# A change to a kernel

A Trainium2 kernel in raw Bass. Each change is traced through the code before it is run; then its result is given, and at the end why.

## The inputs

From the reference program:

~~~python
kernel_name = 'mk_flamingo_gated_d2_seqx_r8_cdb7c4'
~~~

The reference program's inputs, by name, type and shape:

~~~text
x: float32 [64, 128, 128]
ctx_1024: float32 [64, 120, 128]
mask_BxS2_if1: int32 [64, 120]
g_xattn: float32 [2]
g_ffn: float32 [2]
L0_xattn_ln_gamma: float32 [128]
L0_xattn_ln_beta: float32 [128]
L0_xattn_W_in: float32 [128, 1024]
L0_xattn_W_out: float32 [1024, 128]
L0_xattn_b_out: float32 [128]
L0_ffn_Wg_s: float32 [256, 128]
L0_ffn_Wu_s: float32 [256, 128]
L0_ffn_Wd_s: float32 [128, 256]
L0_ffn_Wg: float32 [8, 256, 128]
L0_ffn_Wu: float32 [8, 256, 128]
L0_ffn_Wd: float32 [8, 128, 256]
L0_ffn_Wr: float32 [8, 128]
L0_ffn_rb: float32 [8]
L1_xattn_Wq: float32 [128, 1024]
L1_xattn_bq: float32 [1024]
L1_xattn_Wk: float32 [128, 1024]
L1_xattn_bk: float32 [1024]
L1_xattn_Wv: float32 [128, 1024]
L1_xattn_bv: float32 [1024]
L1_xattn_Wo: float32 [1024, 128]
L1_xattn_bo: float32 [128]
L1_ffn_gate_w: float32 [8, 128]
L1_ffn_correction_bias: float32 [8]
L1_ffn_Wg: float32 [8, 128, 64]
L1_ffn_Wu: float32 [8, 128, 64]
L1_ffn_Wd: float32 [8, 64, 128]
L1_ffn_Wg_s: float32 [128, 64]
L1_ffn_Wu_s: float32 [128, 64]
L1_ffn_Wd_s: float32 [64, 128]
~~~

## The kernel

This version passes the check below. Parts that the changes do not touch are left out, as marked.

~~~python
from contextlib import ExitStack
import concourse.bass as bass
from concourse import mybir
F32 = mybir.dt.float32
F32R = mybir.dt.float32r
I32 = mybir.dt.int32
ALU = mybir.AluOpType
ACT = mybir.ActivationFunctionType
AX_X = mybir.AxisListType.X
B, S, D = 64, 128, 128
SC = 120
H, DH = 16, 64
HD = H * DH
MT = HD // 128
NB = 4
G = B // NB
T = NB * S
TC = NB * SC
E = 8
I0 = 256
U0 = E + 1
U1 = E // 2 + 1
# ... lines 23 to 28 left out
HB = 4
BLK = NB * H // HB
A_BANKS, D_BANKS = 4, 3
RING = 4
D_HALVES = 6
A_JOBS = {"L0A": 2 + MT, "KT": 2 * NB, "L1": 2 + 2 * MT + BLK + 2 * NB - D_HALVES, "R1": 1, "F0": 1 + 2 * U0,
          "F0K": 1 + 2 * U0 + 2 * NB, "F1": U1}
D_JOBS = {"L0A": 2 * NB, "Q": 1, "L0B": BLK + 2 * NB, "L1": 2 * NB + BLK + D_HALVES, "R1": 1, "F0": 2 * U0 + U0,
          "F0K": 2 * U0 + U0, "F1": U1 + 2 * (U1 - 1) + 1}
M_JOBS = {"L0A": 2, "L0B": 1, "L1": 1, "F0": 1, "F0K": 1}
LN1 = {"stat": NB, "aggr": NB, "rstd": 2}
RAISED = {
    "N": {"stat": 2 * NB, "aggr": 2 * NB, "rstd": 9, "xn0": 2 * NB, "x_in": 16, "c_in": 16},
    "L0A": {"vsq": NB, "kn2": NB, "qsq": MT, "qsq_used": MT - 1, "nrm": 8, "logs": 2, "hi": 2, "lo": 2},
    "KT": {"vs": NB},
    "Q": {"scr": 16, "xb": 1},
# ... lines 45 to 51 stand in the diff
for _s in RAISED:
    RAISED[_s] = RAISED[_s] | {"a_full": A_JOBS.get(_s, 0), "a_done": A_JOBS.get(_s, 0),
                               "d_full": D_JOBS.get(_s, 0), "d_done": D_JOBS.get(_s, 0),
                               "m_full": M_JOBS.get(_s, 0), "m_done": M_JOBS.get(_s, 0)}
FIRST = [("N", 0), ("L0A", 0), ("KT", 0), ("Q", 0), ("N", 1), ("L0B", 0), ("L0A", 1), ("F0K", 0), ("Q", 1)]
LOOP = [("N", 2), ("L0B", 1), ("L1", 0), ("L0A", 2), ("R1", 0), ("F0K", 1), ("Q", 2), ("F1", 0)]
LAST = [("L0B", 1), ("L1", 0), ("R1", 0), ("F0", 1), ("F1", 0), ("L1", 1), ("R1", 1), ("F1", 1)]
# ... lines 59 to 61 left out
class At:
# ... lines 63 to 72 left out
    def bank(self, done, banks, k):
        return (raised(self.section[:self.index], done) + k) % banks
# ... lines 75 to 86 left out
def run_stages(eng, programs):
    for n, (stage, d) in enumerate(FIRST):
        programs.get(stage, nothing)(d, At(FIRST, n, 0))
    with eng.Fori(0, TRIPS) as t:
        for n, (stage, d) in enumerate(LOOP):
            programs.get(stage, nothing)(t + d, At(LOOP, n, t))
    for n, (stage, d) in enumerate(LAST):
# ... lines 94 to 100 left out
def g0_job(with_kt, u, half=0):
    return 1 + 2 * u + half + (min(u, 2 * NB) if with_kt else 0)
# ... lines 103 to 119 left out
def u0_job(u, half):
    return half if u == 0 else 2 + 3 * (u - 1) + half
def y0_job(u):
    return 3 * u + 4 if u < U0 - 1 else 3 * u + 2
def u1_job(u):
    return (0, 1)[u] if u < 2 else 3 * u - 3
def y1_job(u, part=0):
    if u == 0:
        return 2
    return (3 * u + 1 if u < U1 - 1 else 3 * u) + part
def flamingo_kernel(nc, x, ctx_in, mask, g_xattn, g_ffn, ln_gamma, ln_beta, w_in, w_out, b_out,
                    w0g, w0u, w0d, w0r, r0b, wq, bq, wk, bk, wv, bv, wo, bo,
                    w1r, c1b, w1g, w1u, w1d, w1gs, w1us, w1ds, out, scratch):
    with ExitStack() as ctx:
        def sb(name, shape, dt=F32):
            return ctx.enter_context(nc.sbuf_tensor(name, shape, dt))
        def sem(name):
            return ctx.enter_context(nc.semaphore(name))
        win_hi, win_lo = sb("win_hi", [128, HD], F32R), sb("win_lo", [128, HD], F32R)
        wout_sb = sb("wout_sb", [128, MT, D])
        wq_hi, wq_lo = sb("wq_hi", [128, HD], F32R), sb("wq_lo", [128, HD], F32R)
        wk_hi, wk_lo = sb("wk_hi", [128, HD], F32R), sb("wk_lo", [128, HD], F32R)
        wv_hi, wv_lo = sb("wv_hi", [128, HD], F32R), sb("wv_lo", [128, HD], F32R)
        wo_sb = sb("wo_sb", [128, MT, D])
# ... lines 144 to 151 stand in the diff
        r0b_sb = sb("r0b_sb", [128, E])
        c1b_sb = sb("c1b_sb", [128, E])
        bq_sb = sb("bq_sb", [128, MT])
        bk_sb = sb("bk_sb", [128, MT])
# ... lines 156 to 165 left out
        before = sb("before", [128, E, E])
# ... lines 167 to 172 left out
        mask_in = sb("mask_in", [128, TC], I32)
# ... lines 174 to 177 left out
        stats = sb("stats", [128, 5 * NB, 6])
        mv = sb("mv", [128, 5 * NB, 2])
        rst = sb("rst", [128, 10, NB])
        held = sb("held", [128, 1])
# ... lines 182 to 190 stand in the diff
        n2 = sb("n2", [128, 2, NB * H])
        lg2 = sb("lg2", [128, 2, NB * H])
        rn0 = sb("rn0", [128, 2, NB * H])
        nw = sb("nw", [128, 2, NB * H])
# ... lines 195 to 199 left out
        er = sb("er", [128, RING, HB * S])
        pT_hid = sb("pT_hid", [128, RING * HB * S])
        pT = pT_hid[0:SC, :].rearrange("p (r h q) -> p r h q", r=RING, h=HB)
        hid = pT_hid[:].rearrange("p (u r t) -> p u r t", u=2, r=2)
        hsum = er[0:H, 0, :]
        ab = sb("ab", [128, 2, NB, S])
        oT = sb("oT", [128, 2, NB, S])
        qsq = [oT[:].rearrange("p a b q -> p a (b q)")[:, k, :] for k in range(2)] + [er[:, 2, :], er[:, 3, :]]
# ... lines 208 to 213 stand in the diff
        rrc = sb("rrc", [128, RING, HB])
        sg = oT[:].rearrange("p a b q -> p a (b q)")
        lgt = sb("lgt", [128, NB, E])
        gth = sb("gth", [128, NB, E])
# ... lines 218 to 236 left out
        w_proj = sem("w_proj")
        w_attn0 = sem("w_attn0")
        w_small = sem("w_small")
        w_ffn0 = sem("w_ffn0")
        w_attn1 = sem("w_attn1")
        w_ffn1 = sem("w_ffn1")
        const = sem("const")
        w_hi, w_lo = sem("w_hi"), sem("w_lo")
        hi_ready, lo_ready = sem("hi_ready"), sem("lo_ready")
# ... lines 246 to 249 left out
        a_full, a_done = sem("a_full"), sem("a_done")
        d_full, d_done = sem("d_full"), sem("d_done")
# ... lines 252 to 257 left out
        qsq_ready, qsq_used = sem("qsq_ready"), sem("qsq_used")
# ... lines 259 to 265 left out
        route, gate_ready, route1, gate1_ready = sem("route"), sem("gate_ready"), sem("route1"), sem("gate1_ready")
# ... lines 267 to 272 left out
        SMALL = [(gamma_sb[:], ln_gamma.rearrange("(p a) -> p a", a=1)), (beta_sb[:], ln_beta.rearrange("(p a) -> p a", a=1)),
                 (gates_in[:, 0:2], g_xattn.rearrange("(a n) -> a n", a=1).broadcast_to([128, 2])),
                 (gates_in[:, 2:4], g_ffn.rearrange("(a n) -> a n", a=1).broadcast_to([128, 2])),
                 (bias0_sb[:], b_out.rearrange("(a n) -> a n", a=1).broadcast_to([128, D])),
                 (bias1_sb[:], bo.rearrange("(a n) -> a n", a=1).broadcast_to([128, D])),
                 (r0b_sb[:], r0b.rearrange("(a n) -> a n", a=1).broadcast_to([128, E])),
                 (c1b_sb[:], c1b.rearrange("(a n) -> a n", a=1).broadcast_to([128, E])),
# ... lines 280 to 291 stand in the diff
                sp.dma_start(x_in[:], x_g[g]).then_inc(x_loaded, 16)
                sp.dma_start(c_in[:], c_g[g]).then_inc(c_loaded, 16)
            def load_logs(g, n):
                sp.dma_start(er[0:SC, n % RING, :].rearrange("p (h q) -> p h q", h=HB),
                             scratch[g, n * HB:(n + 1) * HB, :].unsqueeze(0)
                             .broadcast_to([SC, HB, S])).then_inc(zq_loaded[n % RING], 16)
            def s_l0a(g, at):
# ... lines 299 to 314 stand in the diff
            def s_q(g, at):
                sp.wait_ge(d_done, at("d_done", 1))
                sp.dma_start(scratch[g], qrowT[:]).then_inc(scr_written, 16)
                sp.wait_ge(scr_written, at("scr", 16))
                for n in range(RING):
                    load_logs(g, n)
            def s_l0b(g, at):
                for k in range(2 * NB):
                    if k >= 2:
                        sp.wait_ge(d_done, at("d_done", av_job(k - 2) + 1))
                    rows = scratch[g, NB * H + k * 8:NB * H + k * 8 + 8, :].rearrange("(m r) q -> r m q", r=2)
                    for p in range(2):
                        sp.dma_start(ab[64 * p:64 * p + 64, k % 2, :, :],
                                     rows[p].unsqueeze(0).broadcast_to([64, NB, S])).then_inc(ab_loaded[k % 2], 16)
                    for n in (2 * k + RING, 2 * k + RING + 1):
                        if n < BLK:
                            sp.wait_ge(d_done, at("d_done", s_job(n - RING) + 1))
                            load_logs(g, n)
            def s_f0(g, at):
                if at.section is not FIRST:
                    sp.wait_ge(mask_ready, at("mask"))
                    sp.wait_ge(a_done, at("a_done"))
                sp.dma_start(c_raw[:], c_g[g]).then_inc(craw_loaded, 16)
                sp.dma_start(mask_in[:], mask_g[g].rearrange("(a n) -> a n", a=1).broadcast_to([128, TC])).then_inc(mask_loaded, 16)
            def s_f1(g, at):
                sp.wait_ge(d_done, at("d_done", D_JOBS["F1"]))
                sp.dma_start(out_g[g], x3[:]).then_inc(out_written, 16)
            run_stages(sp, {"N": s_n, "L0A": s_l0a, "Q": s_q, "L0B": s_l0b, "F0": s_f0, "F0K": s_f0, "F1": s_f1})
            sp.wait_ge(out_written, 16 * G + 16)
            sp.wait_ge(scr_written, 16 * G)
        N_CONST = 16
        @block.gpsimd
        def _(pool):
# ... lines 348 to 368 left out
            def rstd_of(at, k, n, src, dst, parts=128):
                pool.tensor_tensor(rst[0:parts, dst, :], src, eps4[0:parts, :], ALU.add).then_inc(rstd, 1)
                pool.wait_ge(rstd, at("rstd", k + 1))
                pool.tensor_tensor(rst[0:parts, dst, :], rst[0:parts, dst, :], minus_half[0:parts, :], ALU.pow).then_inc(rstd, 1)
# ... lines 373 to 391 left out
            def p_l0a(g, at):
                for m in range(MT):
                    pool.wait_ge(a_done, at("a_done", 2 + m + 1))
# ... lines 395 to 397 left out
            def scale_values(at, job_of):
                pool.wait_ge(nrm, at("nrm"))
                for b in range(NB):
                    pool.wait_ge(a_full, at("a_full", job_of(2 * b + 1) + 1))
# ... lines 402 to 412 left out
            def p_l0b(g, at):
                pool.wait_ge(nrm, at("nrm"))
                for n in range(BLK):
# ... lines 416 to 418 left out
                    blk = er[0:SC, n % RING, :].rearrange("p (h q) -> p h q", h=HB)
                    pool.tensor_tensor(blk, blk, zk[:, n * HB:(n + 1) * HB].unsqueeze(2).broadcast_to([SC, HB, S]),
                                       ALU.add).then_inc(zadd, 1)
                p_ln(at, 5)
            def p_l1(g, at):
# ... lines 424 to 426 left out
                for n in range(BLK):
                    blk = er[:, n % RING, 0:HB * SC].rearrange("p (h k) -> p h k", h=HB)
# ... lines 429 to 434 left out
                    scale_values(at, kt_job)
                p_ln(at, 7)
            run_stages(pool, {"N": p_n, "L0A": p_l0a, "KT": p_kt, "Q": p_q, "L0B": p_l0b, "L1": p_l1, "F0": p_f0, "F0K": p_f0})
        @block.scalar
# ... lines 439 to 452 stand in the diff
                nc.scalar.activation(whole, src, func, **norm).then_inc(a_done, 1)
            def a_l0a(g, at):
                for k in range(2):
                    inputs(at, k, bias=beta_sb[:, 0:1], scale=gamma_sb[:, 0:1])
# ... lines 457 to 461 left out
                for m in range(MT):
                    nc.scalar.activation(qT[:, m, :], bank(at, 2 + m), ACT.Copy).then_inc(a_done, 1)
# ... lines 464 to 466 left out
            def keys(at, job, j):
                b, t0 = j // 2, 4 * (j % 2)
                src = bank(at, job)[:, 0:4 * SC].rearrange("p (t k) -> p t k", t=4)
                nc.scalar.activation(kz[0:64, b, t0:t0 + 4, 0, :], src[0:64], ACT.Copy)
                nc.scalar.activation(kz[64:128, b, t0:t0 + 4, 1, :], src[64:128], ACT.Copy).then_inc(a_done, 1)
# ... lines 472 to 480 left out
            def a_l0b(g, at):
                for n in range(BLK):
                    act.wait_ge(zadd, at("zadd", n + 1))
                    nc.scalar.activation(er[0:SC, n % RING, :], er[0:SC, n % RING, :], ACT.Tanh).then_inc(tanh_ready, 1)
            def a_l1(g, at):
                act.wait_ge(w_small, N_SMALL)
# ... lines 487 to 490 left out
                for m in range(MT):
                    nc.scalar.activation(qT[:, m, :], bank(at, 2 + 2 * m), ACT.Identity,
                                         bias=bq_sb[:, m:m + 1]).then_inc(a_done, 1)
                    src = bank(at, 3 + 2 * m)[:, 0:TC].rearrange("p (b k) -> p b k", b=NB)
                    nc.scalar.activation(kz[0:64, :, m, 0, :], src[0:64], ACT.Identity, bias=bk_sb[0:64, m:m + 1])
                    nc.scalar.activation(kz[64:128, :, m, 1, :], src[64:128], ACT.Identity,
                                         bias=bk_sb[64:128, m:m + 1]).then_inc(a_done, 1)
                for s in range(BLK + AV_LAG):
                    if 1 <= s <= BLK:
                        n = s - 1
                        act.wait_ge(rmax, at("rmax", 2 * n + 2))
                        for i in range(HB):
                            row = er[:, n % RING, i * SC:(i + 1) * SC]
# ... lines 504 to 506 left out
                    if T_LAG <= s < BLK + T_LAG:
                        n = s - T_LAG
                        nc.scalar.activation(pT[:, n % RING, :, :], bank(at, t_job(n))[0:SC, :].rearrange(
                            "p (h q) -> p h q", h=HB), ACT.Copy).then_inc(a_done, 1)
                    if s >= AV_LAG + 2 * D_HALVES and (s - AV_LAG) % 2 == 0:
                        k = (s - AV_LAG) // 2
# ... lines 513 to 519 stand in the diff
                if at.before().stage() == "R1":
                    act.wait_ge(d_done, at.before()("d_done", 1))
                    nc.scalar.activation(gth1[:], lgt1[:], ACT.Tanh, scale=0.5).then_inc(gate1_ready, 1)
                act.wait_ge(m_done, at("m_done", 1))
                nc.scalar.activation(gth[:], lgt[:], ACT.Tanh, scale=0.5).then_inc(gate_ready, 1)
                for j in range(2 * U0):
                    if j >= 2:
                        act.wait_ge(d_done, at("d_done", u0_job((j - 2) // 2, j % 2) + 1))
                    nc.scalar.activation(sg[:, j % 2, :], bank(at, g0_job(with_kt, j // 2, j % 2)), ACT.Silu).then_inc(a_done, 1)
# ... lines 529 to 535 stand in the diff
                    nc.scalar.activation(gth1[:], lgt1[:], ACT.Tanh, scale=0.5).then_inc(gate1_ready, 1)
                for j in range(U1):
                    if j >= 2:
                        act.wait_ge(d_done, at("d_done", u1_job(j - 2) + 1))
                    parts = 64 if j == 0 else 128
                    nc.scalar.activation(sg[0:parts, j % 2, :], bank(at, j)[0:parts, :], ACT.Silu).then_inc(a_done, 1)
# ... lines 542 to 550 stand in the diff
            nc.vector.tensor_scalar(wout_sb[:], wout_sb[:], gates[:, 0:1], 0.5, ALU.mult, ALU.mult).then_inc(scaled, 1)
            nc.vector.tensor_scalar(bias0_sb[:], bias0_sb[:], gates[:, 0:1], None, ALU.mult).then_inc(scaled, 1)
            nc.vector.tensor_scalar(bias1_sb[:], bias1_sb[:], gates[:, 1:2], None, ALU.mult).then_inc(scaled, 1)
            def scale_ffn0():
                dve.wait_ge(w_ffn0, 48)
                nc.vector.tensor_scalar(w0d_sb[:], w0d_sb[:], gates[:, 2:3], None, ALU.mult).then_inc(scaled, 1)
            def scale_rest():
                dve.wait_ge(w_attn1, 16)
                nc.vector.tensor_scalar(wo_sb[:], wo_sb[:], gates[:, 1:2], None, ALU.mult).then_inc(scaled, 1)
# ... lines 560 to 566 stand in the diff
            def bank(at, k):
                dve.wait_ge(d_full, at("d_full", k + 1))
                return PD[:, at.bank("d_done", D_BANKS, k), :]
            def row_stats(at, k, src, slot, parts):
                for b in range(NB):
                    nc.vector.bn_stats(stats[0:parts, slot + b, :], src[:, b, :]).then_inc(stat, 1)
                dve.wait_ge(stat, at("stat", k + NB))
                nc.vector.tensor_copy(held[0:parts, :], stats[0:parts, slot, 0:1])
                for b in range(NB):
                    nc.vector.bn_aggr(mv[0:parts, slot + b, :], stats[0:parts, slot + b, :]).then_inc(aggr, 1)
            def normalise(src, dst, slot, r, parts, ready):
                for b in range(NB):
                    nc.vector.tensor_scalar(dst[:, b, :], src[:, b, :], mv[0:parts, slot + b, 0:1],
                                            rst[0:parts, r, b:b + 1], ALU.subtract, ALU.mult).then_inc(ready, 1)
            def input_norms(at, step):
# ... lines 582 to 587 left out
                if step == 2:
                    dve.wait_ge(rstd, at("rstd", 7))
                    normalise(x_in, xn["L0A"], 0, 3, 128, xn0_ready)
# ... lines 591 to 596 left out
                        input_norms(at, step)
                elif at.section is FIRST:
                    scale_ffn0()
            def lower_parts(at):
# ... lines 601 to 607 stand in the diff
                    lower_parts(at)
                def key_norms(b):
                    dve.wait_ge(vsq_ready, at("vsq", b + 1))
                    nc.vector.tensor_reduce(nw[0:SC, 1, b * H:(b + 1) * H],
                                            vsq[:].rearrange("p (h d) -> p h d", h=H), AX_X, ALU.add).then_inc(kn2_ready, 1)
                for j in range(2 * NB):
                    b, half = j // 2, j % 2
                    nc.vector.tensor_copy(v_sb[:, b, half * 512:half * 512 + 512], bank(at, j)[0:SC, :]).then_inc(d_done, 1)
                    if j >= 4 and j % 2 == 0:
                        key_norms((j - 4) // 2)
                    if j == 1 and at.before().stage() == "L1":
                        finish_norm(at.before(), x3, xn["F1"], 6, xn3_ready)
                    if j == 1 and at.before().stage() == "L0B":
                        finish_norm(at.before(), x1, xn["F0"], 5, xn1_ready)
# ... lines 622 to 641 left out
            def residual(at, src, dst):
                dve.wait_ge(xb_ready, at("xb", 1 if at.stage() == "L1" else 0))
                dve.wait_ge(m_full, at("m_full", 1))
                nc.vector.tensor_tensor(dst[:], PM[:].rearrange("p (b d) -> p b d", b=NB), src[:], ALU.add).then_inc(m_done, 1)
                dve.wait_ge(m_done, at("m_done", 1))
            def finish_norm(at, src, dst, r, ready):
                dve.wait_ge(rstd, at("rstd", 2))
                normalise(src, dst, (r - 3) * NB, r, 128, ready)
# ... lines 650 to 668 left out
            def v_l1(g, at):
# ... lines 670 to 677 left out
                def masked_scores(n):
                    blk = er[:, n % RING, 0:HB * SC].rearrange("p (h k) -> p h k", h=HB)
                    if n >= RING:
                        dve.wait_ge(a_full, at("a_full", t_job(n - RING) + 1))
# ... lines 682 to 688 left out
                for j in range(2 * NB):
                    b, half = j // 2, j % 2
                    nc.vector.tensor_copy(v_sb[:, b, half * 512:half * 512 + 512], bank(at, v1_job(j))[0:SC, :]).then_inc(d_done, 1)
# ... lines 692 to 695 left out
                for s in range(EARLY, BLK + 2):
# ... lines 697 to 704 left out
                    if s >= AV_LAG and (s - AV_LAG) % 2 == 0 and (s - AV_LAG) // 2 < D_HALVES:
                        k = (s - AV_LAG) // 2
                        nc.vector.tensor_copy(oT[:, k % 2, :, :], bank(at, ov_job(k)).rearrange("p (m q) -> p m q", m=NB)).then_inc(d_done, 1)
# ... lines 708 to 737 left out
            def router1(at):
                dve.wait_ge(gate1_ready, at("gate1", 1))
                nc.vector.tensor_scalar(prob1[:], gth1[:], 0.5, 0.5, ALU.mult, ALU.add).then_inc(route1, 1)
                dve.wait_ge(route1, at("route1", 1))
                nc.vector.tensor_tensor(biased[:], prob1[:], c1b_sb[:].unsqueeze(1).broadcast_to([128, NB, E]),
                                        ALU.add).then_inc(route1, 1)
                dve.wait_ge(route1, at("route1", 2))
                nc.vector.tensor_tensor(gsum[:], pairs[:, :, :, 0], pairs[:, :, :, 1], ALU.add).then_inc(route1, 1)
                dve.wait_ge(route1, at("route1", 3))
            def router1_groups(at):
                ranks(route1, "route1", at, 3, gsum, before4, E // 2, cmp_a[:, :, 0:E // 2, 0:E // 2], cmp_b[:, :, 0:E // 2, 0:E // 2])
                nc.vector.tensor_scalar(gsel[:], rank[:, :, 0:E // 2], 2.0, None, ALU.is_lt).then_inc(route1, 1)
                dve.wait_ge(route1, at("route1", 9))
                nc.vector.tensor_tensor(choice[:].rearrange("p b (n r) -> p b n r", r=2), pairs,
                                        gsel[:].unsqueeze(3).broadcast_to([128, NB, E // 2, 2]), ALU.mult).then_inc(route1, 1)
                dve.wait_ge(route1, at("route1", 10))
            def router1_experts(at):
                ranks(route1, "route1", at, 10, choice, before, E, cmp_a[:], cmp_b[:])
                nc.vector.scalar_tensor_tensor(flat(wsel), flat(rank), 4.0, flat(prob1), ALU.is_lt, ALU.mult).then_inc(route1, 1)
                dve.wait_ge(route1, at("route1", 16))
                nc.vector.tensor_reduce(wsum[:], wsel[:], AX_X, ALU.add).then_inc(route1, 1)
                dve.wait_ge(route1, at("route1", 17))
                nc.vector.tensor_scalar(wrec[:], wsum[:], 1e-20, 1 / ROUTE_SCALE, ALU.add, ALU.mult).then_inc(route1, 1)
                dve.wait_ge(route1, at("route1", 18))
                nc.vector.reciprocal(wsum[:], wrec[:]).then_inc(route1, 1)
                dve.wait_ge(route1, at("route1", 19))
                nc.vector.tensor_tensor(cw1[:], wsel[:], wsum[:].unsqueeze(2).broadcast_to([128, NB, E]),
                                        ALU.mult).then_inc(route1, 1)
                dve.wait_ge(route1, at("route1", 20))
            def v_f0(g, at):
# ... lines 768 to 770 left out
                for u in range(U0 + 1):
                    if u < U0:
                        for half in range(2):
                            dve.wait_ge(a_done, at("a_done", g0_job(at.stage() == "F0K", u, half) + 1))
                            nc.vector.tensor_tensor(hid[:, u % 2, half, :], bank(at, u0_job(u, half)), sg[:, half, :],
# ... lines 776 to 778 left out
                    if u in (3, 4, 5) and at.before().stage() == "R1":
                        (router1, router1_groups, router1_experts)[u - 3](at.before())
                    if u >= 1:
                        y = bank(at, y0_job(u - 1)).rearrange("p (b d) -> p b d", b=NB)
# ... lines 783 to 791 left out
                dve.wait_ge(d_done, at("d_done", D_JOBS["F0"]))
                row_stats(at, 0, x2, 4 * NB, 128)
                if at.section is LAST:
                    finish_norm(at, x2, xn["L1"], 7, xn2_ready)
            def v_q(g, at):
                nc.vector.tensor_copy(qrowT[:], bank(at, 0)[:, 0:128]).then_inc(d_done, 1)
                if at.section is FIRST and at.before().stage() == "F0K":
                    finish_norm(at.before(), x2, xn["L1"], 7, xn2_ready)
# ... lines 800 to 805 stand in the diff
                    if u < U1:
                        parts = 64 if u == 0 else 128
                        dve.wait_ge(a_done, at("a_done", 1 + u))
                        nc.vector.tensor_tensor(hid[0:parts, u % 2, 0, :], bank(at, u1_job(u))[0:parts, :],
                                                sg[0:parts, u % 2, :], ALU.mult).then_inc(d_done, 1)
                    if u == 1:
                        if at.before().stage() == "R1":
# ... lines 813 to 815 left out
                        y = bank(at, y1_job(0)).rearrange("p (b d) -> p b d", b=NB)
                        nc.vector.tensor_tensor(x3[:], y, x3[:], ALU.add).then_inc(d_done, 1)
                    if u == 2 and at.section is LOOP:
                        finish_norm(at.latest("F0K"), x2, xn["L1"], 7, xn2_ready)
                    if u >= 2:
                        for part in range(2):
                            dve.wait_ge(d_done, at("d_done", y1_job(u - 2, part if u > 2 else 0) + 1))
                            y = bank(at, y1_job(u - 1, part)).rearrange("p (b e d) -> p b e d", b=2, e=2)
                            for r in range(2):
                                e = 2 * (u - 2) + r
                                for b in range(2):
                                    tile = x3[:, 2 * part + b, :]
                                    step = nc.vector.scalar_tensor_tensor(tile, y[:, b, r, :], cw1[:, 2 * part + b, e:e + 1],
# ... lines 829 to 831 left out
                                if r == 0:
                                    dve.wait_ge(added, at("added", 3 * (2 * (u - 2) + part) + 2))
            run_stages(dve, {"N": v_n, "L0A": v_l0a, "Q": v_q, "L0B": v_l0b, "L1": v_l1, "R1": v_r1, "F0": v_f0, "F0K": v_f0, "F1": v_f1})
        @block.tensor
        def _(pe):
            def a_bank(at, k, needs=-10 ** 6):
                done = at("a_done", max(at.freed("a_done", A_BANKS, k), needs))
                if at.section is not FIRST or done > 0:
                    pe.wait_ge(a_done, done)
                return PA[:, at.bank("a_done", A_BANKS, k), :]
            def d_bank(at, k, needs=-10 ** 6):
                done = at("d_done", max(at.freed("d_done", D_BANKS, k), needs))
                if at.section is not FIRST or done > 0:
                    pe.wait_ge(d_done, done)
                return PD[:, at.bank("d_done", D_BANKS, k), :]
# ... lines 847 to 850 left out
            def turn_tiles(at, k, src, parts, width):
                dst = a_bank(at, k)
                for b in range(NB):
                    last = pe.transpose(dst[:, b * width:b * width + width], src[:, b, :], ident[0:parts, 0:parts])
                last.then_inc(a_full, 1)
# ... lines 856 to 869 left out
            def product(dst, left, right, rest=None):
                pe.matmul(dst, left[0], right[0], start=True, stop=False)
                pe.matmul(dst, left[1], right[0], start=False, stop=False)
                if rest is not None:
                    pe.wait_ge(lo_ready, rest)
                return pe.matmul(dst, left[0], right[1], start=False, stop=True)
            def values(at, job, weights, j):
                b, half = j // 2, j % 2
                cols = slice(half * 512, half * 512 + 512)
                product(d_bank(at, job)[0:SC, :], (cT[:, b, :], cT_lo[:, b, :]),
                        (weights[0][:, cols], weights[1][:, cols])).then_inc(d_full, 1)
            def t_l0a(g, at):
                if at.section is FIRST and at.index == 1:
                    pe.wait_ge(const, N_CONST)
                    pe.wait_ge(w_lo, len(PARTS))
# ... lines 885 to 890 left out
                for m in range(MT):
                    rows = slice(m * 128, (m + 1) * 128)
                    dst = a_bank(at, 2 + m)
                    if m == 0:
                        pe.wait_ge(hi_ready, at("hi", 1))
                    product(dst, (win_hi[:, rows], win_lo[:, rows]), (xT[:], xT_lo[:]),
                            at("lo", 1) if m == 0 else None).then_inc(a_full, 1)
                    if m == 0:
                        pe.wait_ge(lo_ready, at("lo", 2))
# ... lines 900 to 902 left out
            def turn_keys(at, job, j):
# ... lines 904 to 908 left out
                last.then_inc(a_full, 1)
# ... lines 910 to 917 left out
            def t_q(g, at):
                pe.wait_ge(nrm, at("nrm", -2))
                pe.transpose(d_bank(at, 0)[:, 0:128], qrow[:].rearrange("p a b -> p (a b)"), ident[:]).then_inc(d_full, 1)
                if at.section is FIRST and at.before().stage() == "F0K":
# ... lines 922 to 929 left out
                    pe.wait_ge(w_small, N_SMALL)
# ... lines 931 to 938 left out
            def project_out(k, weights):
                b, half = k // 2, k % 2
# ... lines 941 to 944 left out
            def t_l0b(g, at):
                pe.wait_ge(scaled, 3)
                for s in range(BLK + 4):
                    if s < BLK:
                        b = s * HB // H
                        if s == 0:
                            pe.wait_ge(a_done, at("a_done"))
# ... lines 952 to 956 left out
                        last.then_inc(d_full, 1)
# ... lines 958 to 963 left out
                    if s >= 3 and s % 2 == 1 and (s - 3) // 2 < 2 * NB:
                        k = (s - 3) // 2
                        pe.wait_ge(vs_ready, at("vs", 0))
                        dst = d_bank(at, av_job(k), s_job(2 * k + 1) + 1)
                        attention_out(dst, k).then_inc(d_full, 1)
# ... lines 969 to 975 left out
            def finish_l1(at):
                pe.wait_ge(a_done, at("a_done", ot_job(2 * NB - 1) + 1))
                project_out(2 * NB - 1, wo_sb).then_inc(m_full, 1)
            def t_l1(g, at):
                pe.wait_ge(craw_loaded, at("craw_in"))
                pe.wait_ge(xn2_ready, at("xn2"))
                turn_tiles(at, 0, xn["L1"], 128, S)
                turn_tiles(at, 1, c_raw, SC, SC)
                if at.before().stage() == "L0B":
                    finish_l0b(at.latest("L0B"))
                def scores(n):
                    b = n * HB // H
                    dst = d_bank(at, s1_job(n))
                    if n < EARLY:
                        pe.wait_ge(a_done, at("a_done", 2 + 4 * (n + 1)))
                    for i in range(2):
                        t = (n * HB + 2 * i) % H // 2
                        last = pe.matmul(dst[:, i * 2 * SC:(i + 1) * 2 * SC], qT[:, t, b * S:(b + 1) * S],
                                         kz[:, b, t, :, :].rearrange("p r k -> p (r k)"), start=True, stop=True)
                    last.then_inc(d_full, 1)
                for m in range(MT):
                    rows = slice(m * 128, (m + 1) * 128)
                    dst = a_bank(at, 2 + 2 * m)
                    if m == 0:
                        pe.wait_ge(hi_ready, at("hi", 1))
                    product(dst, (wq_hi[:, rows], wq_lo[:, rows]), (xT[:], xT_lo[:]),
                            at("lo", 1) if m == 0 else None).then_inc(a_full, 1)
                    dst = a_bank(at, 3 + 2 * m)[:, 0:TC]
# ... lines 1004 to 1010 stand in the diff
                    if m >= 6:
                        scores(m - 6)
                for j in (2 * NB - 2, 2 * NB - 1):
                    values(at, v1_job(j), (wv_hi, wv_lo), j)
                for s in range(EARLY, BLK + AV_LAG + 2):
                    if s < BLK:
                        if s == EARLY:
                            pe.wait_ge(a_done, at("a_done", 2 + 2 * MT))
                        scores(s)
                    if T_LAG <= s < BLK + T_LAG:
                        n = s - T_LAG
                        dst = a_bank(at, t_job(n))
                        pe.wait_ge(pnorm, at("pnorm", n + 1))
                        for i in range(HB):
                            last = pe.transpose(dst[0:SC, i * S:(i + 1) * S], er[:, n % RING, i * SC:(i + 1) * SC], ident[:])
                        last.then_inc(a_full, 1)
                    if s >= AV_LAG + 2 and s % 2 == 0 and (s - AV_LAG - 2) // 2 < 2 * NB - 1:
# ... lines 1028 to 1032 left out
                        else:
                            pe.wait_ge(a_done, at("a_done", ot_job(k) + 1))
                        project_out(k, wo_sb)
                    if s >= AV_LAG and s % 2 == 0 and (s - AV_LAG) // 2 < 2 * NB:
                        k = (s - AV_LAG) // 2
                        if k < D_HALVES:
                            dst = d_bank(at, ov_job(k))
                            pe.wait_ge(a_done, at("a_done", t_job(2 * k + 1) + 1))
                            attention_out(dst, k).then_inc(d_full, 1)
                        else:
                            dst = a_bank(at, ot_job(k), t_job(2 * k + 1) + 1)
                            attention_out(dst, k).then_inc(a_full, 1)
                if at.section is LAST:
                    finish_l1(at)
            def router(dst, xT_of, weights):
                for b in range(NB):
                    last = pe.matmul(dst[:, b * E:(b + 1) * E], xT_of[:, b * S:(b + 1) * S], weights[:], start=True, stop=True)
                return last
            def t_f0(g, at):
# ... lines 1052 to 1061 stand in the diff
                pe.wait_ge(a_done, at("a_done", 1))
                router(PM, xTf, w0r_sb).then_inc(m_full, 1)
                for u in range(U0 + 1):
                    if u < U0:
# ... lines 1066 to 1073 stand in the diff
                        w = U0 - 1 if u == 1 else u - 2
                        dst = d_bank(at, y0_job(u - 1), u0_job(u - 1, 1) + 1)
                        for b in range(NB):
                            for half in range(2):
                                last = pe.matmul(dst[:, b * D:(b + 1) * D], hid[:, (u - 1) % 2, half, b * S:(b + 1) * S],
                                                 w0d_sb[:, w, half, :], start=(half == 0), stop=(half == 1))
                        last.then_inc(d_full, 1)
            def t_r1(g, at):
                pe.wait_ge(xn3_ready, at("xn3"))
                turn_tiles(at, 0, xn["F1"], 128, S)
                if at.before().stage() == "L0A":
# ... lines 1085 to 1097 stand in the diff
                            last = pe.matmul(dst[:, b * D:(b + 1) * D], hid[0:64, 0, 0, b * S:(b + 1) * S],
                                             w1d_sb[0:64, U1 - 1, 0, :], start=True, stop=True)
                        last.then_inc(d_full, 1)
                    if u >= 2:
                        for part in range(2):
                            dst = d_bank(at, y1_job(u - 1, part), u1_job(u - 1) + 1)
                            for i in range(2):
                                b = 2 * part + i
                                last = pe.matmul(dst[:, i * 256:(i + 1) * 256], hid[:, (u - 1) % 2, 0, b * S:(b + 1) * S],
                                                 w1d_sb[:, u - 2, :, :].rearrange("p r d -> p (r d)"), start=True, stop=True)
                            last.then_inc(d_full, 1)
            run_stages(pe, {"L0A": t_l0a, "KT": t_kt, "F0K": t_f0, "Q": t_q, "L0B": t_l0b, "L1": t_l1, "R1": t_r1, "F0": t_f0, "F1": t_f1})
def kernel(**inputs):
# ... lines 1111 to 1115 left out
    def rows(a):
# ... lines 1117 to 1119 left out
    def up0(routed, shared):
        return _np.concatenate([routed, shared[None]]).transpose(2, 0, 1)
    arrays = {
        "x": w["x"], "ctx_in": w["ctx_1024"], "mask": w["mask_BxS2_if1"], "g_xattn": w["g_xattn"], "g_ffn": w["g_ffn"],
        "ln_gamma": w["L0_xattn_ln_gamma"], "ln_beta": w["L0_xattn_ln_beta"],
        "w_in": w["L0_xattn_W_in"], "w_out": rows(w["L0_xattn_W_out"]), "b_out": w["L0_xattn_b_out"],
        "w0g": up0(w["L0_ffn_Wg"], w["L0_ffn_Wg_s"]), "w0u": up0(w["L0_ffn_Wu"], w["L0_ffn_Wu_s"]),
        "w0d": _np.concatenate([w["L0_ffn_Wd"], w["L0_ffn_Wd_s"][None]]).reshape(U0, D, 2, 128).transpose(3, 0, 2, 1),
        "w0r": w["L0_ffn_Wr"].T, "r0b": w["L0_ffn_rb"],
        "wq": w["L1_xattn_Wq"], "bq": w["L1_xattn_bq"].reshape(MT, 128).T,
        "wk": w["L1_xattn_Wk"], "bk": w["L1_xattn_bk"].reshape(MT, 128).T,
        "wv": w["L1_xattn_Wv"], "bv": w["L1_xattn_bv"].reshape(MT, 128).T,
        "wo": rows(w["L1_xattn_Wo"]), "bo": w["L1_xattn_bo"],
        "w1r": w["L1_ffn_gate_w"].T, "c1b": w["L1_ffn_correction_bias"],
        "w1g": pairs(w["L1_ffn_Wg"]), "w1u": pairs(w["L1_ffn_Wu"]),
        "w1d": w["L1_ffn_Wd"].reshape(E // 2, 2, 64, D).transpose(1, 2, 0, 3),
        "w1gs": w["L1_ffn_Wg_s"], "w1us": w["L1_ffn_Wu_s"], "w1ds": w["L1_ffn_Wd_s"],
# ... lines 1137 to 1140 left out
    out = nc.dram_tensor("out", (B, S, D), F32, kind="ExternalOutput").ap()
    scratch = nc.dram_tensor("scratch", (G, 128, 128), F32, kind="Internal").ap()
# ... lines 1143 to 1145 left out
~~~

## The check

Each version is built for the chip and then run in the instruction-level simulator with its race detector on. The run must end, and the outputs must be finite and agree with the reference within bounds. A version can fail by a data race, a semaphore race, a deadlock, NaN or inf, wrong values, a read of memory that it has not written, or a refusal by the build. The simulator fills memory that was never written with NaN and refuses most reads of bytes that still belong to an earlier tile.

## Change 1, to the kernel above

~~~diff
--- before.py
+++ after.py
@@ -45,7 +45,7 @@
     "L0B": LN1 | {"xn1": NB, "zadd": BLK, "tanh": BLK, "zq_in": 16 * BLK // RING, "ab_in": 32 * NB},
     "L1": LN1 | {"hi": 2, "lo": 2, "xn3": NB, "mask": 2, "rmax": 2 * BLK, "exp": BLK, "rsum": BLK, "pnorm": BLK, "xb": 1},
     "F0": LN1 | {"xn2": NB, "route": 7, "gate": 1, "craw_in": 16, "mask_in": 16},
-    "R1": {"gate1": 1, "route1": 20},
+    "R1": {"lo": 1, "gate1": 1, "route1": 20},
     "F1": {"out": 16, "added": 3 * 2 * (U1 - 1)},
 }
 RAISED["F0K"] = RAISED["F0"] | RAISED["KT"]
@@ -144,8 +144,8 @@
         w0g_sb = sb("w0g_sb", [128, U0, I0])
         w0u_sb = sb("w0u_sb", [128, U0, I0])
         w0d_sb = sb("w0d_sb", [128, U0, 2, D])
-        w1g_sb = sb("w1g_sb", [128, U1, 128])
-        w1u_sb = sb("w1u_sb", [128, U1, 128])
+        w1g_hi, w1g_lo = sb("w1g_hi", [128, U1, 128], F32R), sb("w1g_lo", [128, U1, 128], F32R)
+        w1u_hi, w1u_lo = sb("w1u_hi", [128, U1, 128], F32R), sb("w1u_lo", [128, U1, 128], F32R)
         w1d_sb = sb("w1d_sb", [128, U1, 2, D])
         w0r_sb = sb("w0r_sb", [128, E])
         w1r_sb = sb("w1r_sb", [128, E])
@@ -182,9 +182,8 @@
         xn = {k: sb(f"xn_{k}", [128, NB, D]) for k in ("L0A", "F0", "L1")}
         xn["F1"] = xn["L1"]
         xT, xT_lo = sb("xT", [128, T], F32R), sb("xT_lo", [128, T], F32R)
-        xTf = sb("xTf", [128, T])
-        xT3 = sb("xT3", [128, T])
-        cT, cT_lo = sb("cT", [128, NB, SC], F32R), sb("cT_lo", [128, NB, SC], F32R)
+        cx_hi, cx_lo = sb("cx_hi", [128, T], F32R), sb("cx_lo", [128, T], F32R)
+        cT, cT_lo = (part[:, 0:TC].rearrange("p (b k) -> p b k", b=NB) for part in (cx_hi, cx_lo))
         qT = sb("qT", [128, MT, T])
         kz = sb("kz", [128, NB, MT, 2, SC])
         v_sb = sb("v_sb", [SC, NB, HD])
@@ -208,6 +207,8 @@
         vsq = ab[0:SC].rearrange("p a b q -> p (a b q)")
         w_whole = qT[:].rearrange("p m t -> p (m t)").rearrange("p (w n) -> p w n", n=HD)
         x_all, c_all = er[:, 1, :], er[:, 0, 0:TC]
+        xTf = er[:, 2, :]
+        w1_whole = pT_hid[:, 0:2 * U1 * 128].rearrange("p (w n) -> p w n", w=2)
         rmx = sb("rmx", [128, RING, HB])
         nmx = sb("nmx", [128, RING, HB])
         rsm = sb("rsm", [128, RING, HB])
@@ -280,12 +281,17 @@
                  (bq_sb[:], bq), (bk_sb[:], bk), (bv_sb[:], bv), (w0r_sb[:], w0r), (w1r_sb[:], w1r)]
         N_SMALL = 16 * len(SMALL)
         N_FFN1 = 16 * 9
-        PARTS = ((win_hi, win_lo), (wq_hi, wq_lo), (wk_hi, wk_lo), (wv_hi, wv_lo))
+        N_W1 = (U1 - 1) * 128 + 64
+        PARTS = [(hi[:], lo[:], w_whole[:, k, :]) for k, (hi, lo) in
+                 enumerate(((win_hi, win_lo), (wq_hi, wq_lo), (wk_hi, wk_lo), (wv_hi, wv_lo)))]
+        PARTS += [tuple(part[:].rearrange("p u n -> p (u n)")[:, 0:N_W1] for part in parts) + (w1_whole[:, k, 0:N_W1],)
+                  for k, parts in enumerate(((w1g_hi, w1g_lo), (w1u_hi, w1u_lo)))]
         block = ctx.enter_context(nc.Block())
         @block.sync
         def _(sp):
-            for dst, src in SMALL:
-                sp.dma_start(dst, src).then_inc(w_small, 16)
+            def load_small():
+                for dst, src in SMALL:
+                    sp.dma_start(dst, src).then_inc(w_small, 16)
             def s_n(g, at):
                 if not (at.section is FIRST and at.index == 0):
                     sp.wait_ge(xb_ready, at("xb"))
@@ -299,16 +305,16 @@
                 if at.section is FIRST and at.index == 1:
                     for k, src in enumerate((w_in, wq, wk, wv)):
                         sp.dma_start(w_whole[:, k, :], src).then_inc(w_proj, 16)
+                    for k, (routed, shared) in enumerate(((w1g, w1gs), (w1u, w1us))):
+                        sp.dma_start(w1_whole[:, k, 0:N_W1 - 64].rearrange("p (u n) -> p u n", u=U1 - 1), routed).then_inc(w_proj, 16)
+                        sp.dma_start(w1_whole[:, k, N_W1 - 64:N_W1], shared).then_inc(w_proj, 16)
+                    load_small()
                     sp.dma_start(wout_sb[:], w_out).then_inc(w_attn0, 16)
                     sp.dma_start(w0g_sb[:], w0g).then_inc(w_ffn0, 16)
                     sp.dma_start(w0u_sb[:], w0u).then_inc(w_ffn0, 16)
                     sp.dma_start(w0d_sb[:], w0d).then_inc(w_ffn0, 16)
                 if at.section is FIRST and at.index > 1:
                     sp.dma_start(wo_sb[:], wo).then_inc(w_attn1, 16)
-                    sp.dma_start(w1g_sb[:, 0:U1 - 1, :], w1g).then_inc(w_ffn1, 16)
-                    sp.dma_start(w1u_sb[:, 0:U1 - 1, :], w1u).then_inc(w_ffn1, 16)
-                    sp.dma_start(w1g_sb[:, U1 - 1, 0:64], w1gs).then_inc(w_ffn1, 16)
-                    sp.dma_start(w1u_sb[:, U1 - 1, 0:64], w1us).then_inc(w_ffn1, 16)
                     for p in range(2):
                         sp.dma_start(w1d_sb[64 * p:64 * p + 64, 0:U1 - 1, p, :], w1d[p]).then_inc(w_ffn1, 16)
                     sp.dma_start(w1d_sb[0:64, U1 - 1, 0, :], w1ds).then_inc(w_ffn1, 16)
@@ -439,14 +445,14 @@
         def _(act):
             act.wait_ge(w_small, N_SMALL)
             nc.scalar.activation(gates[:], gates_in[:], ACT.Tanh).then_inc(gated, 1)
-            act.wait_ge(w_proj, 16 * len(PARTS))
-            for k, (hi, lo) in enumerate(PARTS):
-                nc.scalar.activation(hi[:], w_whole[:, k, :], ACT.Copy).then_inc(w_hi, 1)
+            act.wait_ge(w_proj, 16 * (4 + 2 * 2))
+            for hi, lo, whole in PARTS:
+                nc.scalar.activation(hi, whole, ACT.Copy).then_inc(w_hi, 1)
             def bank(at, k):
                 act.wait_ge(a_full, at("a_full", k + 1))
                 return PA[:, at.bank("a_done", A_BANKS, k), :]
             def inputs(at, k, **norm):
-                width, hi, whole = ((T, xT[:], x_all), (TC, cT[:].rearrange("p b k -> p (b k)"), c_all))[k]
+                width, hi, whole = ((T, xT[:], x_all), (TC, cT.rearrange("p b k -> p (b k)"), c_all))[k]
                 src = bank(at, k)[:, 0:width]
                 func = ACT.Identity if norm else ACT.Copy
                 nc.scalar.activation(hi, src, func, **norm).then_inc(hi_ready, 1)
@@ -513,7 +519,7 @@
                         nc.scalar.activation(oT[:, k % 2, :, :], bank(at, ot_job(k)).rearrange("p (m q) -> p m q", m=NB),
                                              ACT.Copy).then_inc(a_done, 1)
             def a_f0(g, at):
-                nc.scalar.activation(xTf[:], bank(at, 0), ACT.Copy).then_inc(a_done, 1)
+                nc.scalar.activation(xTf, bank(at, 0), ACT.Copy).then_inc(a_done, 1)
                 with_kt = at.stage() == "F0K"
                 if with_kt:
                     log_norms(at.latest("L0A"))
@@ -529,7 +535,8 @@
                     if with_kt and j % 2 == 1 and j // 2 < 2 * NB:
                         keys(at, kt_job(j // 2), j // 2)
             def a_r1(g, at):
-                nc.scalar.activation(xT3[:], bank(at, 0), ACT.Copy).then_inc(a_done, 1)
+                nc.scalar.activation(cx_hi[:], bank(at, 0), ACT.Copy)
+                nc.scalar.activation(x_all, bank(at, 0), ACT.Copy).then_inc(a_done, 1)
             def a_f1(g, at):
                 if at.before().stage() == "R1":
                     act.wait_ge(d_done, at.before()("d_done", 1))
@@ -542,9 +549,9 @@
             run_stages(act, {"L0A": a_l0a, "KT": a_kt, "F0K": a_f0, "L0B": a_l0b, "L1": a_l1, "R1": a_r1, "F0": a_f0, "F1": a_f1})
         @block.vector
         def _(dve):
-            for k, (hi, lo) in enumerate(PARTS):
+            for k, (hi, lo, whole) in enumerate(PARTS):
                 dve.wait_ge(w_hi, k + 1)
-                nc.vector.tensor_tensor(lo[:], w_whole[:, k, :], hi[:].bitcast(F32), ALU.subtract).then_inc(w_lo, 1)
+                nc.vector.tensor_tensor(lo, whole, hi.bitcast(F32), ALU.subtract).then_inc(w_lo, 1)
             dve.wait_ge(const, N_CONST)
             dve.wait_ge(gated, 1)
             dve.wait_ge(w_attn0, 16)
@@ -560,7 +567,7 @@
                 for m in range(MT):
                     nc.vector.tensor_copy(oT[:].rearrange("p a b q -> p (a b) q")[:, m, :],
                                           bv_sb[:, m:m + 1].broadcast_to([128, 128])).then_inc(bvb, 1)
-                dve.wait_ge(w_ffn1, 16 * 7)
+                dve.wait_ge(w_ffn1, 16 * 3)
                 nc.vector.tensor_scalar(w1d_sb[:], w1d_sb[:], gates[:, 3:4], None, ALU.mult).then_inc(scaled, 1)
                 dve.wait_ge(bias1_full, 1)
                 nc.vector.tensor_tensor(bias1_sb[:], PM[:, 0:D], bias1_sb[:], ALU.add).then_inc(scaled, 1)
@@ -601,7 +608,7 @@
                 dve.wait_ge(a_done, at("a_done", 1))
                 nc.vector.tensor_tensor(xT_lo[:], x_all, xT[:].bitcast(F32), ALU.subtract).then_inc(lo_ready, 1)
                 dve.wait_ge(a_done, at("a_done", 2))
-                nc.vector.tensor_tensor(cT_lo[:], c_all.rearrange("p (b k) -> p b k", b=NB), cT[:].bitcast(F32),
+                nc.vector.tensor_tensor(cT_lo, c_all.rearrange("p (b k) -> p b k", b=NB), cT.bitcast(F32),
                                         ALU.subtract).then_inc(lo_ready, 1)
             def v_l0a(g, at):
                 if at.section is FIRST:
@@ -800,6 +807,8 @@
                 if at.section is FIRST and at.before().stage() == "F0K":
                     scale_rest()
             def v_r1(g, at):
+                dve.wait_ge(a_done, at("a_done", 1))
+                nc.vector.tensor_tensor(cx_lo[:], x_all, cx_hi[:].bitcast(F32), ALU.subtract).then_inc(lo_ready, 1)
                 nc.vector.tensor_copy(lgt1[:], bank(at, 0)[:, 0:NB * E].rearrange("p (b e) -> p b e", b=NB)).then_inc(d_done, 1)
             def v_f1(g, at):
                 for u in range(U1 + 1):
@@ -1004,7 +1013,7 @@
                     if m == 0:
                         pe.wait_ge(hi_ready, at("hi", 2))
                     product(dst, (wk_hi[:, rows], wk_lo[:, rows]),
-                            (cT[:].rearrange("p b k -> p (b k)"), cT_lo[:].rearrange("p b k -> p (b k)")),
+                            (cT.rearrange("p b k -> p (b k)"), cT_lo.rearrange("p b k -> p (b k)")),
                             at("lo", 2) if m == 0 else None).then_inc(a_full, 1)
                     if m >= 2:
                         values(at, v1_job(m - 2), (wv_hi, wv_lo), m - 2)
@@ -1052,10 +1061,10 @@
                 if at.section is FIRST:
                     pe.wait_ge(scaled, 4)
                 pe.wait_ge(xn1_ready, at("xn1"))
-                turn_tiles(at, 0, xn["F0"], 128, S)
                 with_kt = at.stage() == "F0K"
                 if at.before().stage() == "L0A":
                     last_head_norms(at.before())
+                turn_tiles(at, 0, xn["F0"], 128, S)
                 if with_kt:
                     turn_head_norms(at.latest("L0A"))
                 m_bank(at)
@@ -1066,8 +1075,8 @@
                         w = U0 - 1 if u == 0 else u - 1
                         for half in range(2):
                             cols = slice(half * 128, half * 128 + 128)
-                            pe.matmul(a_bank(at, g0_job(with_kt, u, half)), w0g_sb[:, w, cols], xTf[:], start=True, stop=True).then_inc(a_full, 1)
-                            pe.matmul(d_bank(at, u0_job(u, half)), w0u_sb[:, w, cols], xTf[:], start=True, stop=True).then_inc(d_full, 1)
+                            pe.matmul(a_bank(at, g0_job(with_kt, u, half)), w0g_sb[:, w, cols], xTf, start=True, stop=True).then_inc(a_full, 1)
+                            pe.matmul(d_bank(at, u0_job(u, half)), w0u_sb[:, w, cols], xTf, start=True, stop=True).then_inc(d_full, 1)
                     if with_kt and u < 2 * NB:
                         turn_keys(at, kt_job(u), u)
                     if u >= 1:
@@ -1085,13 +1094,17 @@
                     last_head_norms(at.before())
                 dst = d_bank(at, 0)
                 pe.wait_ge(a_done, at("a_done", 1))
-                router(dst, xT3, w1r_sb).then_inc(d_full, 1)
+                router(dst, x_all, w1r_sb).then_inc(d_full, 1)
             def t_f1(g, at):
                 for u in range(U1 + 1):
                     if u < U1:
                         w, rows = (U1 - 1, 64) if u == 0 else (u - 1, 128)
-                        pe.matmul(a_bank(at, u)[0:rows, :], w1g_sb[:, w, 0:rows], xT3[:], start=True, stop=True).then_inc(a_full, 1)
-                        pe.matmul(d_bank(at, u1_job(u))[0:rows, :], w1u_sb[:, w, 0:rows], xT3[:], start=True, stop=True).then_inc(d_full, 1)
+                        if u == 0:
+                            pe.wait_ge(lo_ready, at("lo"))
+                        product(a_bank(at, u)[0:rows, :], (w1g_hi[:, w, 0:rows], w1g_lo[:, w, 0:rows]),
+                                (cx_hi[:], cx_lo[:])).then_inc(a_full, 1)
+                        product(d_bank(at, u1_job(u))[0:rows, :], (w1u_hi[:, w, 0:rows], w1u_lo[:, w, 0:rows]),
+                                (cx_hi[:], cx_lo[:])).then_inc(d_full, 1)
                     if u == 1:
                         dst = d_bank(at, y1_job(0), u1_job(0) + 1)
                         for b in range(NB):
~~~

### Trace

1. The hunks, in order.
 - `RAISED["R1"]` gains `"lo": 1`.
 - `w1g_sb`/`w1u_sb` become F32R hi/lo pairs.
 - `xTf`, `xT3`, `cT`, `cT_lo` buffers go. `cx_hi`/`cx_lo` arrive, and `cT`/`cT_lo` are views of their first TC columns.
 - `xTf` becomes `er[:, 2, :]`; `w1_whole` is a view of `pT_hid`.
 - `PARTS` grows to 6 triples.
 - SP: `load_small` moves into the first `s_l0a`, four w1 loads move to `w_proj`, and `w_ffn1` keeps three.
 - ACT: `w_proj` wait, hi loop, `a_f0`, and `a_r1` writing `cx_hi` and `x_all`.
 - DVE: lo loop, `w_ffn1` wait 48, `cT_lo`, and a new subtraction in `v_r1`.
 - PE: `cT` spelling, `turn_tiles` moved after `last_head_norms`, router on `x_all`, and F1 through `product`.

2. Setup counts. `w_proj` receives 4 projection loads plus 2 per w1 tensor, 8 in all, hence 128. ACT waits `16 * (4 + 2 * 2)` = 128, so every load has landed. `w_hi` rises 6 times and DVE waits 1..6. PE waits `len(PARTS)` = 6. `w_ffn1` now has two `w1d` loads and `w1ds`, 48, and DVE waits 48. `N_FFN1` = 144 exceeded even the seven old increments shown, so no wait on it could have been met by those loads; the printed code does not use it.

3. Could moving `load_small` deadlock the start? ACT opens with `act.wait_ge(w_small, N_SMALL)`. SP runs `s_n` at index 0, where its wait is skipped, then `s_l0a` at index 1, whose printed setup DMAs wait on nothing. All of SMALL is issued; no cycle.

4. Staging shapes. `w1_whole` uses 2*5*128 = 1280 of the 2048 columns of `pT_hid`. N_W1 = 4*128+64 = 576. The routed load fills 0:512 of each half, the shared load 512:576, and the copies read exactly 0:576. F1 with u = 0 reads w = 4, columns 0:64, flat 512:576; u = 1..4 read w = 0..3, flat 0:512. The unwritten 576:640 is never read.

5. Is `w1_whole` overwritten before it is used? `pT_hid` next takes `pT`, written by DVE in the first L0B, and then `hid`, written by DVE in the first F0K (`hid[:, u % 2, half, :]`). ACT's reads end before `w_hi` reaches 6, which DVE awaits in its setup. DVE's own reads raise `w_lo`, PE awaits 6 before its first L0A product, and DVE's L0B multiply follows PE results. `hid` is first written in F0K, later still. Closed.

6. F32R legality. ACT writes `cx_hi`, `w1g_hi`, `w1u_hi` as F32R and DVE writes the lo parts as F32R. The views keep 4-byte elements, so `hi.bitcast(F32)` does not change a shape. `product` gets [128, 64 or 128] stationary and [128, 512] moving operands. One matmul writes 512 fp32, one bank, as the Trainium skill's PSUM page requires, and only its first has `start=True`. F1's `product` calls still make one a_full and one d_full per u.

7. Does R1 destroy a live `cT`? In LOOP the order is L0A, R1, F0K, Q, F1. Readers of `cT` and `cT_lo` are DVE's `lower_parts` and PE's `values`; the eight L0A value jobs match `D_JOBS["L0A"]` = 8 and belong to L0A. `a_r1` goes through `bank(at, 0)`, which waits for the a_full on the last transpose of `turn_tiles`. PE issues that after L0A's matmuls, and the Trainium skill's TensorE page has MATMULs complete in program order. DVE's reads precede its `lo_ready`, which PE awaited. `cx_lo` is written after `dve.wait_ge(a_done, at("a_done", 1))`, so the same chain covers it.

8. Do `cx_hi`/`cx_lo` survive until F1? F0K and Q contain no `inputs` call; their printed SP loads go to `c_raw`, `mask_in`, `scratch` and `er`. The next writer of `cT` is L1's `inputs`, after PE's L1 transposes, which follow F1's matmuls. In LAST the order R1(0), F0, F1(0), L1(1), R1(1), F1(1) gives the same separation.

9. F1's wait. `pe.wait_ge(lo_ready, at("lo"))` counts everything raised before F1. L0A adds 2, L1 adds 2 and R1 now adds 1, so one LOOP trip adds 5, with all three from DVE in stage order. The total includes R1's subtraction. That subtraction waits on R1's a_done, carried by the `x_all` copy, after the `cx_hi` copy. ScalarE is strict FIFO by the TensorE page; is that completion of the unsignalled copy? Both copies read one bank and run on one in-order engine, and `keys` relies on the same form with its first activation unsignalled. The Trainium skill does warn of same-engine hazards without a semaphore, such as reading the predecessor's output; here the second copy reads PSUM, and consumers wait on the later completion. No overtaking appears.

10. `x_all` = `er[:, 1, :]` in R1. Earlier uses are L0A's copy, read by DVE and closed through `lo_ready` and PE, or in LAST the L1 ring, whose last readers are PE transposes after `pnorm`. `turn_tiles` in R1 follows both. Next writers: Q's `load_logs`, which waits on the d_done of Q's copy, after PE's router and DVE's subtraction; or L1's `inputs` in LAST, again after PE. `qsq` uses rings 2 and 3 and `hsum` ring 0, so R1's transposes ahead of `last_head_norms` do no harm on ring 1.

11. `xTf` = `er[:, 2, :]` is the sharper alias, since `qsq[2]` is the same memory. In FIRST, F0K follows L0A directly. PE now runs `last_head_norms` before `turn_tiles`, so the a_full that releases `a_f0` comes after the last square-sum reads. In LOOP, `t_r1` makes those calls a stage earlier. In LAST no L0A intervenes.
 Can the moved `turn_tiles` deadlock? `last_head_norms` depends on L0A squares, which Pool forms from L0A's a_done, before F0's jobs. Its body is left out, but nothing printed makes L0A wait on F0's transposes.

12. The tail of `xTf`. F0's last gate/up matmuls at u = 8 read it. Q's loads wait for d_done of a PE transpose issued after them. In LAST, L1's scores reach `er` through d_full after them too. `hsum` in F0K uses ring 0. Closed.

13. `v_r1` adds a wait ahead of `bank(at, 0)`. ACT's R1 job needs only PE's `turn_tiles`, and that needs `xn3_ready`, on which the old d_full wait already depended. No new cycle. Both subtraction inputs start at partition 0, so the VectorE quadrant warning does not apply.

14. Space per partition: the w1 tensors add 5120 B, `xTf`/`xT3` free 4096, and `cx` adds 256; net +1280 B. Many declarations are left out, so the total cannot be formed. Values: hi*hi + lo*hi + hi*lo omits only lo*lo, and the R1 router keeps an fp32 copy, so expert choice is not coarsened.

15. The riskiest access is ACT's write of `er[:, 2, :]` against `qsq[2]`, closed by the moved `turn_tiles`; next is `cx_hi` over `cT`, closed by R1's a_full wait. No fault follows from the printed lines. The remaining doubt is SBUF space and left-out users of `er`. The forecast is a pass.

Verdict before the run: it passes the check (chance of passing: 83 in 100).

### Result

The version passed the check.

## Why change 1 passed

A near version failed with a data race:

~~~text
RaceCondition: Single-core race (core 0)
WRITE(er) without proper synchronization with prior op READ(er) which is PE instruction #328, but this WRITE is only synchronized with PE instructions through #326.
Prior Instruction I-5243 :  PE Matmult wait:S[qsq_ready]>=15 out=[dt.float32@PM_set:[[512, 16], [1, 512]]] in=[dt.float32@er_set+1024:[[2048, 128], [1, 512]], dt.float32@head_of_set+96:[[128, 128], [1, 16]]] start_tensor_calc=False stop_tensor_calc=False tile_size=(128, 32) tile_position=(0, 0)  update:S[qsq_used]++1
[cut]
~~~

From that version to this one:

~~~diff
--- before.py
+++ after.py
@@ -1062,8 +1062,8 @@
                     pe.wait_ge(scaled, 4)
                 pe.wait_ge(xn1_ready, at("xn1"))
-                turn_tiles(at, 0, xn["F0"], 128, S)
                 with_kt = at.stage() == "F0K"
                 if at.before().stage() == "L0A":
                     last_head_norms(at.before())
+                turn_tiles(at, 0, xn["F0"], 128, S)
                 if with_kt:
                     turn_head_norms(at.latest("L0A"))
~~~

The easiest place to break is `xTf = er[:, 2, :]`, because `qsq[2]` is `er[:, 2, :]` too. In FIRST, F0K directly follows L0A, and the end of the PE's square-sum work over `qsq` runs inside `t_f0` as `last_head_norms(at.before())`. ACT's write of `xTf` waits only for job 0's `a_full`, raised by the last transpose of `turn_tiles`. With `turn_tiles` after `last_head_norms`, that increment follows those reads on the PE, whose matmuls complete in program order (Trainium skill, TensorE page).

The near version issues `turn_tiles` first, so `a_full` can release ACT before the reads. Its message shows a PE matmul reading `er_set+1024`, 512 columns wide: 1024 / (HB * S = 512) is ring slot 2. It waits `qsq_ready` >= 15, which is 8 + 7, so m = 6 of the second L0A, the one before F0K. The later write is ordered only through PE #326, while the read is #328. The message cuts off the writer; it is likely the `xTf` copy in `a_f0`. The rule, from the code and the message: a signal on a PE matmul or transpose covers the PE reads issued before it, not later ones. In LOOP, `t_r1` calls `last_head_norms` a stage before F0K.

On a chip. No chip run of this version is shown, and a pass in the simulator leaves that open.

The trace in hindsight. The forecast was right. Step 11 decided it: it found the alias of `xTf` with `qsq[2]` and named the moved `turn_tiles` as what orders them. Step 7's list of readers is incomplete: L1's key product on the PE, with `wk_hi` and `wk_lo`, also reads `cT` and `cT_lo`. Those reads are issued before R1's transposes too, so the step's conclusion stands. Recounts agree: `w_proj` 16 * 8 = 128, N_W1 = 576, staging 1280 of 2048 columns, 5 `lo_ready` increments per LOOP trip, and 5120 - 4096 + 256 = 1280 bytes per partition. Step 11 leaned on the left-out body of `last_head_norms`; the near version's message now shows a `qsq` read on the PE after the point the write was synchronized to. Step 14 left the space total open; the pass settles that it builds, and that left-out users of `er` cause no race in the simulator.

To carry over. When a buffer is removed and its name becomes a slice of a ring that other stages use, list the reads of that slice deferred into the next stage, and check that the signal releasing the new write is raised by a compute instruction issued after them.
